# A change to a kernel

A Trainium2 kernel in Tile for eight cores. Each change is traced through the code before it is run; then its result is given, and at the end why.

## The inputs

From the reference program:

~~~python
kernel_name = 'mk_seq_postln_d1_jaxref_r8_444841'
~~~

The reference program's inputs, by name, type and shape, before any split over the cores:

~~~text
L0_attn_x: bfloat16 [4, 1024, 128]
L0_attn_log_A_diag: bfloat16 [128, 16]
L0_attn_B_w: bfloat16 [16, 128]
L0_attn_C_w: bfloat16 [128, 16]
L0_attn_D_vec: bfloat16 [128]
L0_ffn_ln1_w: bfloat16 [128]
L0_ffn_ln1_b: bfloat16 [128]
L0_ffn_ln2_w: bfloat16 [128]
L0_ffn_ln2_b: bfloat16 [128]
L0_ffn_conv_w: bfloat16 [128, 1, 3]
L0_ffn_attn_w: bfloat16 [128, 384]
L0_ffn_proj_w: bfloat16 [128, 128]
L0_ffn_router_w: bfloat16 [128, 4]
L0_ffn_expert_wv: bfloat16 [4, 128, 1024]
L0_ffn_expert_proj: bfloat16 [4, 512, 128]
~~~

## The kernel

This version passes the check below. Parts that the changes do not touch are left out, as marked.

~~~python
import numpy as np
import concourse.bass as bass
import concourse.tile as tile
from concourse import mybir
F32 = mybir.dt.float32
BF = mybir.dt.bfloat16
ALU = mybir.AluOpType
ACTF = mybir.ActivationFunctionType
AX = mybir.AxisListType
EPS = 1e-5
FULL = 31.9
SHIFT = (14.0 * float(np.sqrt(8.0)), -34.0 * float(np.sqrt(8.0)))
S8 = float(1.0 / np.sqrt(8.0))
def input_shard_spec():
    return {"L0_attn_x": (("core_a", "core_b"), None, None)}
def _tables():
    p = np.arange(128)
    ident = np.eye(128, dtype=np.float32)
    l = np.arange(8)
    j = p // 16
    negpow = np.where(l[None] >= j[:, None], -(l[None] - j[:, None]), -1e30).astype(np.float32)
    wscale = -(7 - j)[:, None].astype(np.float32)
# ... lines 23 to 28 left out
    def rope(t):
        fr = t[..., None] * inv
        return [np.cos(fr).reshape(128, -1), np.sin(fr).reshape(128, -1)]
    ck = rope(p[:, None] + 128 * np.arange(8)[None])
    u = np.arange(64)
    bd = (p[:, None] // 8 == np.arange(16)[None]) / 256.0
    dyn = []
    for par in (0, 1):
        msk = np.where(p[:, None] <= 2 * u[None] + par, 3e38, 0.0)
        dyn.append(np.concatenate([msk] + rope(256 * np.arange(4)[None] + 2 * p[:, None] + par) + ck
                                  + [bd, -1.42 - 0.3 * np.log(2.0 * p[:, None] + par + 1.0)], 1))
    return cst, np.stack(dyn).reshape(256, -1).astype(np.float32)
def body(tc, ins, outs, dbg=None):
    nc = tc.nc
    cst_np, dyn_np = _tables()
    V, A, G, T, S = nc.vector, nc.scalar, nc.gpsimd, nc.tensor, nc.sync
# ... lines 45 to 48 left out
    with (
        tc.tile_pool(name="cst", bufs=1) as cp,
        tc.tile_pool(name="work", bufs=2) as wp,
        tc.tile_pool(name="pt", bufs=6) as ppool,
        tc.tile_pool(name="big", bufs=2, space=bass.MemoryType.PSUM) as bigp,
        tc.tile_pool(name="acc", bufs=1, space=bass.MemoryType.PSUM) as accp,
        tc.tile_pool(name="mid", bufs=3, space=bass.MemoryType.PSUM) as midp,
    ):
        def sb(name, shape, dt=F32):
            return cp.tile(shape, dt, name=name)
        def big(name):
            return bigp.tile([128, 1024], F32, name=name, tag="big")
        def mid(name, dt=F32):
            return midp.tile([128, 512 if dt == F32 else 1024], dt, name=name, tag="mid")
        sched = tc.manual_schedule()
        sched.__enter__()
        dma = lambda q, dst, src: q.dma_start(out=dst, in_=src)
        xt = sb("xt", [128, 1024], BF)
        lA = sb("lA", [128, 16], BF)
        Cw = sb("Cw", [128, 16], BF)
        rows = sb("rows", [48, 128], BF)
        rows2 = sb("rows2", [3, 128], BF)
        cst = sb("cst", [128, cst_np.shape[1]])
        convw = sb("convw", [128, 3], BF)
        wqkv = sb("wqkv", [128, 384], BF)
        dyn = sb("dyn", [128, dyn_np.shape[1]])
        projw = sb("projw", [128, 128], BF)
        rtw = sb("rtw", [128, 4], BF)
# ... lines 77 to 79 left out
        dyn_d = nc.inline_tensor(dyn_np, name="dyn_t")
        fold16 = lambda t: t.flatten().rearrange("(g r) -> g r", g=16)
        dma(S, xt[:], x_in[0].rearrange("(c l) d -> c (l d)", l=8))
        dma(A, lA[:], ins["L0_attn_log_A_diag"][:, :])
# ... lines 84 to 105 left out
        def take(n):
            r = cst[:, o[0]:o[0] + n]
            o[0] += n
            return r
        negpow, wscale, d16, negl, d8 = take(8), take(1), take(16), take(8), take(8)
        ident_t = sb("ident", [128, 128])
# ... lines 112 to 122 left out
        V.memset(dec[:, :, 0:1], 0.0)
        hT = sb("hT", [128, 1026])
        V.memset(hT[:, 0:2], 0.0)
        Vst = sb("Vst", [128, 8, 16, 32], BF)
        V.memset(Vst[:, :, :, 16:32], 1.0)
        V.tensor_copy(out=identb[:], in_=ident)
        epsc = sb("epsc", [128, 2])
        G.memset(epsc[:, 0:1], -0.5)
        heat = accp.tile([128, 512], F32, name="heat", tag="O")
        def warmup(n, w=512, heat=heat):
            for _ in range(n):
                T.matmul(heat[:, 0:w], warm[:, 0:128], warm[:, 0:w], start=True, stop=True)
        warmup(5)
        rep = sb("rep", [128, 2, 8, 16], BF)
        V.tensor_copy(out=rep[:, 0], in_=lA[:].unsqueeze(1).to_broadcast([128, 8, 16]))
        G.tensor_copy(out=rep[:, 1], in_=Cw[:].unsqueeze(1).to_broadcast([128, 8, 16]))
        XT = sb("XT", [128, 8, 128], BF)
        ec_ps = mid("ec_ps", BF)
        xTv = [big("xT%d" % h)[:, 0:512].bitcast(BF) for h in range(2)]
        def xt_half(h):
            for l in range(4):
                T.transpose(xTv[h][:, l * 128:(l + 1) * 128], xt[:, (4 * h + l) * 128:(4 * h + l + 1) * 128], identb[:])
            V.tensor_copy(out=XT[:, 4 * h:4 * h + 4].rearrange("p a b -> p (a b)"), in_=xTv[h][:, 0:512])
        xt_half(0)
        warmup(1, 128)
        T.transpose(ec_ps[:, 0:128], rep[:, 0].rearrange("p a b -> p (a b)"), identb[:])
        xt_half(1)
        warmup(1, 256)
        pt_ps = mid("pt_ps", BF)
        T.transpose(pt_ps[:, 0:48], rows[:], identb[0:48, 0:48])
        ET = sb("ET", [128, 128])
# ... lines 154 to 156 left out
        W = sb("W", [128, 128, 16])
        def make_w(q):
            V.tensor_tensor(out=W[:, 32 * q:32 * q + 32], in0=Gf[:, 32 * q:32 * q + 32].unsqueeze(2).to_broadcast([128, 32, 16]),
                            in1=d16.unsqueeze(1).to_broadcast([128, 32, 16]), op=ALU.mult)
        V.tensor_copy(out=Zb[:, 112:128], in_=pt_ps[:, 0:16])
# ... lines 162 to 169 left out
        bt_ps = mid("bt_ps")
        warmup(1, 256)
        for j in range(8):
            T.matmul(bt_ps[:, 0:128], Zb[:, 112 - 16 * j:240 - 16 * j], XT[:, j], start=(j == 0), stop=(j == 7))
        warmup(1)
        def make_dec(q):
            A.copy(out=dec[:, 4 * q:4 * q + 4, 1:128], in_=A8[:, 4 * q:4 * q + 4].unsqueeze(2).to_broadcast([128, 4, 127]))
# ... lines 177 to 187 left out
        CT = sb("CT", [128, 128])
# ... lines 189 to 201 left out
        CA = sb("CA", [128, 16, 8, 8])
        def make_ca(h):
            G.tensor_tensor(out=CA[:, 8 * h:8 * h + 8].rearrange("p g l d -> p (g l) d"),
                            in0=a2[:, 8 * h:8 * h + 8].rearrange("p g l -> p (g l)").unsqueeze(2).to_broadcast([128, 64, 8]),
                            in1=d8.unsqueeze(1).to_broadcast([128, 64, 8]), op=ALU.mult)
        M = sb("M", [128, 8, 128])
        def make_m(l0):
            for l in range(l0, l0 + 4):
                A.activation(M[:, l], ET[:], ACTF.Exp, scale=negpow[:, l:l + 1])
            G.tensor_tensor(out=M[:, l0:l0 + 4], in0=M[:, l0:l0 + 4], in1=CT[:].unsqueeze(1).to_broadcast([128, 4, 128]), op=ALU.mult)
# ... lines 212 to 234 left out
        for i in range(2):
            XK = sb("XK%d" % i, [128, 3, 16, 32], BF)
# ... lines 237 to 250 left out
        GM = sb("GM", [128, 144], BF)
# ... lines 252 to 265 left out
        H = sb("H", [128, 16, 128])
# ... lines 267 to 269 left out
        U = []
        def ustep(q):
            U.append(mid("U%d" % q))
            for k in range(4):
                g = 4 * q + k
                T.matmul(U[q][:, k * 128:(k + 1) * 128], W[:, g * 8:(g + 1) * 8, :].rearrange("p a b -> p (a b)"), Bs, start=True, stop=True)
            V.tensor_tensor_scan(out=H[:, 4 * q:4 * q + 4].rearrange("p a b -> p (a b)"),
                                 data0=dec[:, 4 * q:4 * q + 4].rearrange("p a b -> p (a b)"),
                                 data1=U[q][:], initial=0.0, op0=ALU.mult, op1=ALU.add)
        def hca(q):
            for g in range(4 * q, 4 * q + 4):
                T.matmul(yb[g // 8][:, g % 8 * 64:g % 8 * 64 + 64], H[:, g], CA[:, g].rearrange("p l d -> p (l d)"), start=False, stop=False, skip_group_check=True)
        def skip(b):
            for l in range(8):
                for h in range(2):
                    T.matmul(yv[b][:, :, l, :], XT[:, l], dg[:, h, 64 * b:64 * b + 64], start=(l == 0 and h == 0), stop=False, skip_group_check=True)
        def inchunk(b):
            for l0 in (0, 4):
                T.matmul(yv[b][:, :, l0:l0 + 4, :], Bt, M4[:, 8 * b:8 * b + 8, l0:l0 + 4, :], start=False, stop=(l0 == 4), skip_group_check=True)
# ... lines 289 to 299 left out
        inchunk(1)
        warmup(15)
        st = sb("st", [128, 8, 2, 6])
        mv = sb("mv", [128, 8, 2])
        ysb = sb("ysb", [128, 16, 8, 8])
# ... lines 305 to 307 left out
        for l in range(8):
            V.bn_stats(out=st[:, l, 0], in_=yv[0][:, :, l, :])
        A.copy(out=ysb[:, 0:8].rearrange("p g l d -> p (g l d)"), in_=yb[0][:, 0:512])
        for l in range(8):
            V.bn_stats(out=st[:, l, 1], in_=yv[1][:, :, l, :])
        A.copy(out=ysb[:, 8:16].rearrange("p g l d -> p (g l d)"), in_=yb[1][:, 0:512])
        for l in range(8):
            V.bn_aggr(out=mv[:, l], in_=st[:, l])
        var = sb("var", [128, 2, 8])
        V.tensor_scalar(out=var[:, 0], in0=mv[:, :, 1], scalar1=1.0 + EPS, scalar2=EPS * EPS, op0=ALU.mult, op1=ALU.add)
        V.tensor_scalar(out=var[:, 1], in0=mv[:, :, 1], scalar1=EPS, scalar2=None, op0=ALU.add)
        r = sb("r", [128, 2, 8])
        A.activation(r[:], var[:], ACTF.Sqrt)
        V.reciprocal(out=r[:], in_=r[:])
        mr = sb("mr", [128, 2, 8])
        V.scalar_tensor_tensor(out=mr[:], in0=r[:], scalar=-1.0, in1=mv[:, :, 0].unsqueeze(1).to_broadcast([128, 2, 8]), op0=ALU.mult, op1=ALU.mult)
        h1 = sb("h1", [128, 8, 128])
        ysl = lambda l: ysb[:, :, l, :]
        hd8 = lambda ap: ap.rearrange("p (g d) -> p g d", d=8)
        for l in range(8):
            if l in (1, 4, 6):
# ... lines 329 to 333 left out
        for l in range(8):
            T.transpose(tp[l // 4][:, l % 4 * 128:l % 4 * 128 + 128], h1[:, l], ident)
        warmup(9)
        hTv = hT[:, 2:1026].rearrange("d (c l) -> d l c", l=8)
        def evac(a, h, eng):
            c = slice(32 * a, 32 * a + 32)
            dst, src = hTv[:, 4 * h:4 * h + 4, c], tp[h][:, 0:512].rearrange("d (l c) -> d l c", l=4)[:, :, c]
            if eng is V:
                V.tensor_scalar(out=dst, in0=src, scalar1=lw1, scalar2=lb1, op0=ALU.mult, op1=ALU.add)
            else:
                A.activation(dst, src, ACTF.Identity, scale=lw1, bias=lb1)
# ... lines 345 to 347 left out
        def residual(ls):
            for l in ls:
                G.tensor_scalar(out=hd8(x1[:, l]), in0=ysl(l), scalar1=r[:, 1, l:l + 1], scalar2=mr[:, 1, l:l + 1], op0=ALU.mult, op1=ALU.add)
        def residual_out():
            for a in range(4):
                S.dma_start(out=x1q[:, a, :], in_=x1p[32 * a:32 * a + 32, :, bass.ds(par, 1), :])
        free = [3]
        def need(k):
            while free[0] < k:
                yield
            free[0] -= k
        hd = lambda ap: ap.rearrange("p (h d) -> p h d", d=8)
        bc = lambda ap: ap.unsqueeze(1).to_broadcast([128, 16, 8])
        class Prep:
            def __init__(self, a):
                self.a, self.s0, self.s1 = a, a * 256, a * 256 + 256
                self.XK = XKs[a % 2]
                self.XK2 = self.XK[:, 0:2].rearrange("p b h r -> p (b h) r")
            def wt(self, name, shape, dt=F32):
                return wp.tile(shape, dt, name="%s_%d" % (name, self.a), tag=name)
            def conv_dve(self):
                s0, s1 = self.s0, self.s1
                V.tensor_scalar(out=hc[:, s0:s1], in0=hT[:, s0:s1], scalar1=convf[:, 0:1], scalar2=None, op0=ALU.mult)
                for t in (1, 2):
                    V.scalar_tensor_tensor(out=hc[:, s0:s1], in0=hT[:, s0 + t:s1 + t], scalar=convf[:, t:t + 1], in1=hc[:, s0:s1], op0=ALU.mult, op1=ALU.add)
            def taps_act(self):
                s0, s1 = self.s0, self.s1
                self.tp = [hc[:, s0:s1], self.wt("tap1", [128, 256])[:], self.wt("tap2", [128, 256])[:]]
                for t in range(3):
                    A.activation(self.tp[t], hT[:, s0 + t:s1 + t], ACTF.Copy, scale=convf[:, t:t + 1])
            def taps_pool(self):
                s0, s1 = self.s0, self.s1
                self.tp = [hc[:, s0:s1], self.wt("tap1", [128, 256])[:], self.wt("tap2", [128, 256])[:]]
                for t in range(3):
                    G.tensor_tensor(out=self.tp[t], in0=hT[:, s0 + t:s1 + t], in1=convf[:, t:t + 1].to_broadcast([128, 256]), op=ALU.mult)
            def taps_sum(self):
                G.tensor_add(out=self.tp[0], in0=self.tp[0], in1=self.tp[1])
                G.tensor_add(out=self.tp[0], in0=self.tp[0], in1=self.tp[2])
            def hi(self, copy):
                copy(out=hcb[:, 0, self.s0:self.s1], in_=hc[:, self.s0:self.s1])
            def lo(self, eng):
                eng.tensor_sub(out=hcb[:, 1, self.s0:self.s1], in0=hc[:, self.s0:self.s1], in1=hcb[:, 0, self.s0:self.s1])
            def own(self, copy):
                copy(out=hcq[:, self.a], in_=hcb[:, :, self.s0:self.s1].rearrange("d e (r p) -> d e r p", p=2)[:, :, :, bass.ds(par, 1)])
# ... lines 392 to 404 left out
            def rope_k(self, b):
                a, KQ = self.a, self.KQ
                V.tensor_tensor(out=self.t1[:, b], in0=hd(KQ[b][:, 0:128]), in1=bc(ck4[:, 2 * a + b]), op=ALU.mult)
                V.tensor_tensor(out=self.t2[:, b], in0=hd(KQ[b][:, 128:256]), in1=bc(sk4[:, 2 * a + b]), op=ALU.mult)
            def rope_q(self, b):
                V.tensor_tensor(out=self.u[b][:], in0=hd(self.KQ[b][:, 384:512]), in1=bc((cq4, sq4)[b][:, self.a]), op=ALU.mult)
            def rope(self, b):
                self.rope_k(b)
                self.rope_q(b)
            def v_hi(self):
                for b in (1, 0):
                    A.copy(out=Vst[:, 2 * self.a + b, :, 0:8], in_=self.vv[b])
            def v_lo(self):
                for b in range(2):
                    V.tensor_sub(out=Vst[:, 2 * self.a + b, :, 8:16], in0=self.vv[b], in1=Vst[:, 2 * self.a + b, :, 0:8])
            def k_sum(self, eng):
                eng.tensor_add(out=self.kf[:, 0:2], in0=self.t1[:], in1=self.t2[:])
            def q_sum(self):
                G.tensor_add(out=self.kf[:, 2], in0=self.u[0][:], in1=self.u[1][:])
            def k_hi(self, copy):
                copy(out=self.XK2[:, :, 0:24].rearrange("p x (s d) -> p x s d", d=8)[:, :, 0:3:2],
                     in_=self.kf[:, 0:2].rearrange("p b h d -> p (b h) d").unsqueeze(2).to_broadcast([128, 32, 2, 8]))
            def k_lo(self, eng):
                eng.tensor_sub(out=self.XK2[:, :, 8:16], in0=self.kf[:, 0:2].rearrange("p b h d -> p (b h) d"), in1=self.XK2[:, :, 0:8])
            def q_hi(self):
                G.tensor_copy(out=self.XK[:, 2, :, 0:16].rearrange("p h (s d) -> p h s d", d=8), in_=self.kf[:, 2].unsqueeze(2).to_broadcast([128, 16, 2, 8]))
            def q_lo(self):
                G.tensor_sub(out=self.XK[:, 2, :, 16:24], in0=self.kf[:, 2], in1=self.XK[:, 2, :, 0:8])
            def q_turn(self, kp):
                self.kp = kp
                T.transpose(kp[:, 288:416], self.kf[:, 2].rearrange("p h d -> p (h d)"), ident)
                self.qT = self.wt("qT", [128, 128], BF)
            def q_turned(self, copy):
                copy(out=self.qT[:], in_=self.kp[:, 288:416])
            def moments(self):
                T.matmul(self.kp[:, 144:288], self.qT[:], GM[:], start=True, stop=True)
            def mean2(self):
                self.mu = self.kp[:, 272:288]
                self.mu2 = self.wt("mu2", [128, 16])
                A.activation(self.mu2[:], self.mu, ACTF.Square)
            def power(self):
                pr_ = self.wt("pr", [128, 16, 8])
                V.tensor_tensor(out=pr_[:], in0=hd(self.kp[:, 144:272]), in1=self.kf[:, 2], op=ALU.mult)
                V.tensor_reduce(out=self.n2[:], in_=pr_[:], axis=AX.X, op=ALU.add)
            def shift(self):
                V.tensor_sub(out=self.n2[:], in0=self.n2[:], in1=self.mu2[:])
                V.tensor_scalar(out=self.n2[:], in0=self.n2[:], scalar1=0.0, scalar2=None, op0=ALU.max)
                shi = self.wt("shi", [128, 16], mybir.dt.int32)
                V.tensor_scalar(out=shi[:], in0=self.n2[:].bitcast(mybir.dt.int32), scalar1=0.5, scalar2=float(0x1FBD1DF5), op0=ALU.mult, op1=ALU.add)
                V.scalar_tensor_tensor(out=self.XK[:, 2, :, 24], in0=shi[:].bitcast(F32), scalar=cfew if self.a == 0 else -2.8, in1=self.mu, op0=ALU.mult, op1=ALU.subtract)
            def k_turn(self, kt):
                self.kt = kt
                for m in range(4):
                    for b in range(2):
                        T.transpose(kt[:, m * 256 + b * 128:m * 256 + b * 128 + 128], self.XK[:, b, 4 * m:4 * m + 4, :].rearrange("p h r -> p (h r)"), identb[:])
            def k_stack(self, mh, copy):
                copy(out=Kst[:, mh:mh + 2, self.s0:self.s1], in_=self.kt[:, 256 * mh:256 * mh + 512].rearrange("p (m k) -> p m k", m=2))
            def q_stack_turn(self, qt):
                self.qt = qt
                for m in range(4):
                    T.transpose(qt[:, m * 128:m * 128 + 128], self.XK[:, 2, 4 * m:4 * m + 4, :].rearrange("p h r -> p (h r)"), identb[:])
            def q_stack(self, mh, copy):
                for g in range(4):
                    copy(out=Qbd[32 * g:32 * g + 32, self.a, mh:mh + 2, g], in_=self.qt[32 * g:32 * g + 32, 128 * mh:128 * mh + 256].rearrange("p (m k) -> p m k", m=2))
            def q_blocks(self):
                qs = self.wt("qs", [128, 512], BF)
                V.tensor_copy(out=qs[:], in_=self.qt[:, 0:512])
                for g in range(4):
                    V.tensor_copy(out=Qbd[32 * g:32 * g + 32, self.a, :, g], in_=qs[32 * g:32 * g + 32, :].rearrange("p (m k) -> p m k", m=4))
        def gram(p, kp):
            kb = sb("kb", [128, 2, 128], BF)
            V.tensor_copy(out=kb[:], in_=p.kf[:, 0:2].rearrange("p b h d -> p b (h d)"))
            warmup(2)
            for b in range(2):
                T.matmul(kp[:, 0:128], kb[:, b], kb[:, b], start=(b == 0), stop=(b == 1))
            for b in range(2):
                T.matmul(kp[:, 128:129], kb[:, b], p.XK[:, b, 0, 24:25], start=(b == 0), stop=(b == 1))
        def gram_mask(kp):
            V.tensor_tensor(out=hd(GM[:, 0:128]), in0=hd(kp[:, 0:128]), in1=bd16.unsqueeze(2).to_broadcast([128, 16, 8]), op=ALU.mult)
            V.tensor_scalar(out=GM[:, 128:144], in0=bd16, scalar1=kp[:, 128:129], scalar2=None, op0=ALU.mult)
        def prep_first():
# ... lines 486 to 540 left out
            p.q_stack(2, A.copy)
            st = [{"a": 0, "banks": b} for b in steps(0)]
            phase(st[0])
            q.rope_q(1)
            q.q_sum()
# ... lines 546 to 549 left out
            q.q_turned(V.tensor_copy)
            phase(st[1])
            q.k_hi(A.copy)
            q.q_hi()
# ... lines 554 to 557 left out
            q.power()
            phase(st[2])
            q.shift()
            q.k_turn(mid("kt1", BF))
            phase(None)
            qt1 = mid("qt1", BF)
            q.q_stack_turn(qt1)
# ... lines 565 to 574 left out
            q.q_stack(2, V.tensor_copy)
            phase({"a": 1, "banks": steps(1)[0]})
            G.memset(n2.XK[:, 2, :, 25], SHIFT[1])
            n2.rope_q(0)
# ... lines 579 to 582 left out
            n2.rope_k(1)
            n2.k_sum(G)
            n2.q_turned(V.tensor_copy)
            n2.v_hi()
            n2.v_lo()
            free[0] -= 1
            return n2, n3
        def finish(p):
            p.mean2()
            p.power()
            p.shift()
            free[0] += 1
            yield
            yield from need(1)
            p.k_turn(mid("kt%d" % p.a, BF))
            yield
            for mh in (0, 2):
                p.k_stack(mh, A.copy if p.a == 2 else V.tensor_copy)
            free[0] += 1
            yield from need(1)
            p.q_stack_turn(mid("qt%d" % p.a, BF))
            yield
            if p.a == 2:
                p.q_stack(0, V.tensor_copy)
                p.q_stack(2, V.tensor_copy)
            else:
                p.q_blocks()
            free[0] += 1
        def prep(p):
            a = p.a
            if a == 3:
                yield from need(2)
                p.project([mid("KQ%d_%d" % (a, t)) for t in range(2)])
                yield
                p.rope(0)
                p.rope(1)
                p.v_hi()
                p.v_lo()
                free[0] += 2
                p.k_sum(G)
                p.q_sum()
                yield
            if a == 3:
                yield from need(1)
                p.q_turn(mid("kp%d" % a))
                p.q_turned(V.tensor_copy)
            p.q_hi()
            p.k_hi(G.tensor_copy)
            p.q_lo()
            p.k_lo(G)
            yield
            p.moments()
            yield
            yield from finish(p)
        ob = sb("ob", [128, 4, 128], BF)
        rls = sb("rls", [128, 4, 16])
        okf = sb("okf", [128, 64])
        okb = sb("okb", [128, 64], BF)
        oks = sb("oks", [128, 1])
        flag = sb("flag", [128, 1], BF)
        flags = sb("flags", [128, 8, 1], BF)
        unsafe = sb("unsafe", [1, 1], mybir.dt.int32)
        ev = sb("ev", [128, 4, 8, 128], BF)
        ev2 = sb("ev2", [128, 4, 8, 128], BF)
        ov = out[:, :, :].rearrange("b (a q p) d -> a q b (p d)", a=4, p=2)
        def check_sums(cnt):
            rf = rls[:].rearrange("p a h -> p (a h)")
            G.tensor_scalar(out=okf[:], in0=rf, scalar1=1e-30, scalar2=None, op0=ALU.is_ge)
            G.tensor_scalar(out=okb[:], in0=rf, scalar1=1e30, scalar2=None, op0=ALU.is_le)
            G.tensor_tensor(out=okb[:], in0=okb[:], in1=okf[:], op=ALU.mult)
            yield
            T.matmul(cnt[:, 0:64], ones[:], okb[:], start=True, stop=True)
            yield
            V.tensor_reduce(out=oks[:], in_=cnt[:, 0:64], axis=AX.X, op=ALU.add)
            V.tensor_scalar(out=flag[:], in0=oks[:], scalar1=FULL, scalar2=None, op0=ALU.is_lt)
            yield
        def share(cc, n, dst, src, repeat):
            cc.remote_dma_broadcast_einops(dst, src, remote_sem=cc.sems[n], repeat=repeat)
            cc.wait_inc(cc.sems[n], 16, acquire=[dst])
        def send(cc, a, dst):
            share(cc, a, dst[:, a:a + 1], ob[:, a:a + 1], "R q a d -> S q a R d")
            for i, q in enumerate((S, A) if a >= 2 else (S,)):
                n = 4 if a < 2 else 2
                q.dma_start(out=ov[a][:, n * i:n * i + n], in_=dst[:, a, 2 * n * i:2 * n * i + 2 * n].rearrange("q (b p) d -> q b (p d)", p=2))
        def true_max(a):
            n = 256 * (a + 1)
            mx = wp.tile([128, 16], F32, name="tm%d" % a, tag="tm")
            for h in range(16):
                m, g = h // 4, h % 4
                sp = big("tm%d_%d" % (a, h))
                for k0 in range(0, n, 512):
                    k1 = min(n, k0 + 512)
                    T.matmul(sp[:, k0:k1], Qbd[32 * g:32 * g + 32, a, m, g], Kst[32 * g:32 * g + 32, m, k0:k1], start=True, stop=True)
                V.tensor_tensor(out=sp[:, n - 256:n], in0=sp[:, n - 256:n], in1=mq[:].rearrange("p i k -> p (i k)"), op=ALU.min)
                V.tensor_reduce(out=mx[:, h:h + 1], in_=sp[:, 0:n], axis=AX.X, op=ALU.max)
            V.tensor_scalar(out=Xm[:, :, 26], in0=mx[:], scalar1=-1.0, scalar2=None, op0=ALU.mult)
            V.scalar_tensor_tensor(out=Xm[:, :, 27], in0=mx[:], scalar=-1.0, in1=Xm[:, :, 26], op0=ALU.mult, op1=ALU.subtract)
            qt = mid("tq%d" % a, BF)[:, 0:512]
            for m in range(4):
                T.transpose(qt[:, m * 128:m * 128 + 128], Xm[:, 4 * m:4 * m + 4, :].rearrange("p h r -> p (h r)"), identb[:])
            for g in range(4):
                qv = Qbd[32 * g:32 * g + 32, a, :, g]
                V.tensor_tensor(out=qv, in0=qv, in1=qt[32 * g:32 * g + 32].rearrange("p (m k) -> p m k", m=4), op=ALU.add)
        def true_max_masks():
            V.memset(Xm[:], 0.0)
            V.memset(mq[:, 0], 3e38)
            V.memset(mq[:, 1], -3e38)
            mt = mid("mt", BF)
            T.transpose(mt[:, 0:128], maskb[:], identb[:])
            for i in range(2):
                rows_ = slice(64 * i, 64 * i + 64)
                V.tensor_scalar(out=mq[rows_, i], in0=mt[rows_, 0:128], scalar1=1.5e38, scalar2=2.0, op0=ALU.subtract, op1=ALU.mult)
        def rstd(dst, var):
            V.tensor_scalar(out=dst, in0=var, scalar1=EPS, scalar2=None, op0=ALU.add)
            G.tensor_tensor(out=dst, in0=dst, in1=epsc[:, 0:1], op=ALU.pow)
        def layer_stats(src, nm):
            s6 = wp.tile([128, 6], F32, name="s6" + nm, tag="s6")
            m2 = wp.tile([128, 2], F32, name="m2" + nm, tag="m2")
            rs = wp.tile([128, 1], F32, name="rs" + nm, tag="rs")
            V.bn_stats(out=s6[:], in_=src)
            V.bn_aggr(out=m2[:], in_=s6[:])
            rstd(rs[:], m2[:, 1:2])
            return m2[:, 0:1], rs[:]
        accs, left, got = {}, {}, {}
        def pv(st):
            a, P, banks = st["a"], st["P"], st["banks"]
            fresh = a not in accs
            if fresh:
                accs[a] = accp.tile([128, 512], F32, name="O%d" % a, tag="O")
                left[a] = 16 * (2 * a + 2)
            O = accs[a]
            for b in range(2):
                for m, i, q0, col in banks[b]:
                    w = 128 - q0
                    for g in range(4):
                        h, c = 4 * m + g, col + g * w
                        left[a] -= 1
                        T.matmul(O[q0:128, h * 32:h * 32 + 32], P[:, b, c:c + w], Vst[:, i, h, :],
                                 start=fresh, stop=left[a] == 0, skip_group_check=True)
                        fresh = False
            if left[a] == 0:
                got[a] = norm(a, O)
        def qk(st):
            a, banks = st["a"], st["banks"]
            sp = st["sp"] = big("s%d_%s" % (a, "_".join(str(t) for t in banks[0][0])))
            for b in range(2):
                for m, i, q0, col in banks[b]:
                    w = 128 - q0
                    c0 = b * 512 + col
                    T.matmul(sp[:, c0:c0 + 4 * w].rearrange("p (g k) -> p g k", g=4), Kst[:, m, i * 128:(i + 1) * 128],
                             Qbd[:, a, m, :, q0:128], start=True, stop=True)
        def expo(st):
            a, banks = st["a"], st["banks"]
            sp = st["sp"]
            if st.get("redo"):
                diag(sp[:], st)
            P = st["P"] = ppool.tile([128, 2, 512], BF, name="P%d_%s" % (a, "_".join(str(t) for t in banks[0][0])), tag="P")
            A.activation(P[:].rearrange("p b k -> p (b k)"), sp[:], ACTF.Exp, scale=S8)
        def diag(v, st):
            m, i, q0, col = st["banks"][0][0]
            if i >= 2 * st["a"]:
                w = 128 - q0
                ap = v.rearrange("p (n k) -> p n k", k=w)[:, :, 0:64]
                V.tensor_tensor(out=ap, in0=ap, in1=maskb[:, 0:64].unsqueeze(1).to_broadcast([128, 1024 // w, 64]), op=ALU.min)
        def msk(st):
            diag(st["P"][:].rearrange("p b k -> p (b k)"), st)
        pipe = []
        def phase(new):
            pipe.append(new)
            for fn, st in zip((qk, expo, msk, pv), pipe[::-1]):
                if st is not None:
                    fn(st)
            del pipe[:-3]
        def steps(a):
            d = 2 * a
            out = [[[(m, d, 0, 0)], [(m + 1, d, 0, 0)]] for m in (0, 2)]
            out.append([[(m, d + 1, 64, 0), (m + 1, d + 1, 64, 256)] for m in (0, 2)])
            for m in range(4):
                out += [[[(m, i, 0, 0)], [(m, i + 1, 0, 0)]] for i in range(0, d, 2)]
            return out
        def attn(a):
            for banks in steps(a):
                step(a, banks)
        def norm(a, O):
            O3 = O[:].rearrange("p (h e) -> p h e", e=32)
            rl = rls[:, a]
            V.reciprocal(out=rl, in_=O3[:, :, 16])
            ys = wp.tile([128, 16, 8], F32, name="ys%d" % a, tag="ys")
            V.tensor_reduce(out=ys[:], in_=O3[:, :, 0:16].rearrange("p h (t d) -> p h d t", t=2), axis=AX.X, op=ALU.add)
            V.tensor_tensor(out=ys[:], in0=ys[:], in1=rl.unsqueeze(2).to_broadcast([128, 16, 8]), op=ALU.mult)
            if dbg: dbg("ys%d" % a, ys[:].rearrange("p h d -> p (h d)"))
            return ys
        held = [True]
        def tail(a):
            while a not in got:
                yield
            ys = got[a]
            last = a == 3
            E = V if last else G
            def wt(name, shape, dt=F32):
                return wp.tile(shape, dt, name="%s_%d" % (name, a), tag=name)
            yield from need(1)
            t0 = mid("t0_%d" % a)
            T.transpose(t0[:, 0:128], ys[:].rearrange("p h d -> p (h d)"), ident)
            yield "T0"
            yT = wt("yT", [128, 128])
            V.tensor_copy(out=yT[:], in_=t0[:, 0:128])
            yield "yT"
            T.matmul(t0[:, 128:256], yT[:], projf[:], start=True, stop=True)
            yield "proj"
            x2 = wt("x2", [128, 128])
            V.tensor_add(out=x2[:], in0=t0[:, 128:256], in1=x1q[:, a])
            free[0] += 1
            if dbg: dbg("x2_%d" % a, x2[:])
            mu, rs = layer_stats(x2[:], "a%d" % a)
            yield "x2"
            xs = wt("xs", [128, 128])
            if not last:
                G.tensor_add(out=xs[:], in0=x2[:], in1=x1q[:, a])
            yield
            z = wt("z", [128, 128])
            V.tensor_scalar(out=z[:], in0=x2[:], scalar1=mu, scalar2=rs, op0=ALU.subtract, op1=ALU.mult)
            h2 = wt("h2", [128, 128])
            h2b = wt("h2b", [128, 128], BF)
            G.tensor_mul(out=h2[:], in0=z[:], in1=ln2f[:, 0:128])
            G.tensor_add(out=h2b[:], in0=h2[:], in1=ln2f[:, 128:256])
            if last:
                G.tensor_add(out=xs[:], in0=x2[:], in1=x1q[:, a])
            yield "z"
            yield from need(1)
            t1 = mid("t1_%d" % a)
            T.transpose(t1[:, 0:128], z[:], ident)
            yield "Tz"
            hTt = wt("hTt", [128, 128])
            V.tensor_scalar(out=hTt[:], in0=t1[:, 0:128], scalar1=ln2cf[:, 0:1], scalar2=ln2cf[:, 1:2], op0=ALU.mult, op1=ALU.add)
            yield "hT"
            T.matmul(t1[:, 128:132], hTt[:], rtf[:], start=True, stop=True)
            yield "rt"
            mx = wt("mx", [128, 1])
            V.tensor_reduce(out=mx[:], in_=t1[:, 128:132], axis=AX.X, op=ALU.max)
            mk = wt("mk", [128, 4])
            V.tensor_scalar(out=mk[:], in0=t1[:, 128:132], scalar1=mx[:], scalar2=None, op0=ALU.is_ge)
            free[0] += 1
            hb4 = wt("hb4", [128, 4, 128], BF)
            for e in range(4):
                if last and e % 2:
                    A.activation(hb4[:, e], h2b[:], ACTF.Copy, scale=mk[:, e:e + 1])
                else:
                    V.tensor_scalar(out=hb4[:, e], in0=h2b[:], scalar1=mk[:, e:e + 1], scalar2=None, op0=ALU.mult)
            yield "mk"
            yield from need(1)
            hm_ps = mid("hm%d" % a, BF)
            for e in (0, 2, 1, 3):
                T.transpose(hm_ps[:, e * 128:(e + 1) * 128], hb4[:, e], identb[:])
            yield "hmT"
            hm = wt("hms", [128, 4, 128], BF)
            V.tensor_copy(out=hm[:].rearrange("p e t -> p (e t)"), in_=hm_ps[:, 0:512])
            free[0] += 1
            yield "hm"
            while a == 2 and held:
                yield
            th = wt("th", [128, 512])
            gs = wt("gs", [128, 512])
            ac = wt("ac", [128, 4, 128], BF)
            acf = ac[:].rearrange("p f t -> p (f t)")
            n = 2 if last else 1
            w = 512 // n
            if last:
                g_ps = [big("g%d_%d" % (a, k)) for k in range(2)]
                yield from need(2)
                v_ps = [mid("v%d_%d" % (a, k)) for k in range(2)]
            elif a == 2:
                g_ps, v_ps = [big("g%d" % a)], [big("v%d" % a)]
            else:
                yield from need(2)
                g_ps, v_ps = [mid("g%d" % a)], [mid("v%d" % a)]
            for part in range(2):
                for ft in range(4):
                    f0 = part * 512 + ft * 128
                    dst = (g_ps, v_ps)[part][ft * 128 // w][:, ft * 128 % w:ft * 128 % w + 128]
                    for e in range(4):
                        T.matmul(dst, wv[:, e, f0:f0 + 128], hm[:, e], start=(e == 0), stop=(e == 3))
                    if ft % 2 == 1:
                        yield "gv"[part] + str(ft // 2)
                        if part == 0 and (last or ft == 3):
                            k = ft * 128 // w
                            A.activation(th[:, k * w:k * w + w], g_ps[k][:, 0:w], ACTF.Tanh, scale=0.5)
                            yield "~th%d" % k
                if part == 0:
                    for k in range(n):
                        V.scalar_tensor_tensor(out=gs[:, k * w:k * w + w], in0=th[:, k * w:k * w + w], scalar=1.0, in1=g_ps[k][:, 0:w], op0=ALU.add, op1=ALU.mult)
                    yield "~gs"
            for k in range(n):
                V.scalar_tensor_tensor(out=acf[:, k * w:k * w + w], in0=gs[:, k * w:k * w + w], scalar=0.5, in1=v_ps[k][:, 0:w], op0=ALU.mult, op1=ALU.mult)
            if a != 2:
                free[0] += 2
            yield "ac"
            yield
            if last:
                yield from need(1)
                po = [mid("po%d_0" % a)[:, 0:256], big("po%d_1" % a)[:, 0:256]]
            else:
                yield from need(2)
                po = [mid("po%d_%d" % (a, i))[:, 0:256] for i in range(2)]
            for i in range(2):
                for ft in range(4):
                    T.matmul(po[i], ac[:, ft], ep[:, ft, 2 * i:2 * i + 2].rearrange("p e c -> p (e c)"), start=(ft == 0), stop=(ft == 3))
                yield "~po%d" % i
            yield
            for e in range(4):
                pe_ = po[e // 2][:, e % 2 * 128:e % 2 * 128 + 128]
                if a == 2:
                    sel = wp.tile([128, 128], F32, name="sel%d" % e, tag="sel%d" % e)
                    A.activation(sel[:], pe_, ACTF.Copy, scale=mk[:, e:e + 1])
                    G.tensor_add(out=xs[:], in0=xs[:], in1=sel[:])
                else:
                    V.scalar_tensor_tensor(out=xs[:], in0=pe_, scalar=mk[:, e:e + 1], in1=xs[:], op0=ALU.mult, op1=ALU.add)
                if e % 2:
                    yield "~sel%d" % (e // 2)
            free[0] += 1 if last else 2
            mu, rs = layer_stats(xs[:], "b%d" % a)
            yield "st"
            yield
            V.tensor_scalar(out=ob[:, a], in0=xs[:], scalar1=mu, scalar2=rs, op0=ALU.subtract, op1=ALU.mult)
            yield "~ob"
        def advance(gens, times=1):
            for _ in range(times):
                for g in list(gens):
                    if next(g, "end") == "end":
                        gens.remove(g)
        if True:
            n2, n3 = prep_first()
            pr = [None, None, prep(n2), prep(n3)]
            sched.__exit__(None, None, None)
            gone = set()
            cx = tc.collective(replica_groups=[list(range(8))], shared_outs=[ev[:], flags[:]], sems=5)
            cc = cx.__enter__()
            def tail_send(a):
                yield from tail(a)
                send(cc, a, ev)
            tl = [tail_send(a) for a in range(4)]
            plan = [[], [pr[2]] * 3, [tl[0], pr[3], tl[1]], [tl[0], tl[1], tl[2]]]
            def turn(g):
                while True:
                    at = next(g, "end")
                    if not (at or "").startswith("~"):
                        return at
            def work(gens):
                for g in list(gens):
                    if g in gone or turn(g) == "end":
                        gone.add(g)
                        gens.remove(g)
            for a in range(1, 4):
                while pr[a] is not None and pr[a] not in gone:
                    work([pr[a]])
                bg = list(plan[a])
                for banks in steps(a)[a == 1:]:
                    phase({"a": a, "banks": banks})
                    work(bg)
            for _ in range(40):
                work(bg)
            held.clear()
            two, three = tl[2], tl[3]
            def run(g, *to):
                for label in to:
                    for _ in range(50):
                        if next(g, label) == label:
                            break
                    else:
                        raise AssertionError(label)
            with tc.manual_schedule():
                phase(None)
                phase(None)
                run(two, "g0")
                phase(None)
                run(two, "g1")
                cnt = accp.tile([128, 512], F32, name="cnt", tag="O")
                check = check_sums(cnt)
                heat_up = lambda n: warmup(n, 448, cnt[:, 64:512])
                next(check)
                run(three, "T0")
                heat_up(1)
                run(two, "~th0")
                run(three, "yT")
                run(two, "~gs")
                run(three, "proj")
                run(two, "v0", "v1")
                next(check)
                run(three, "x2")
                run(two, "ac")
                heat_up(2)
                run(three, "z", "Tz")
                next(check)
                run(three, "hT")
                share(cc, 4, flags[:], flag[:], "R q f -> S q R f")
                run(two, "~po0")
                run(three, "rt")
                run(two, "~po1", "~sel0")
                heat_up(2)
                run(three, "mk")
                run(two, "~sel1")
                run(three, "hmT")
                heat_up(1)
                run(three, "hm")
                run(two, "st")
                run(three, "g0", "~th0", "g1", "~th1", "~gs", "v0", "v1", "ac")
                run(two, "end")
                V.tensor_reduce(out=unsafe[:], in_=flags[0:1, :, 0], axis=AX.X, op=ALU.max)
                run(three, "end")
            cx.__exit__(None, None, None)
            bad = nc.values_load(unsafe[0:1, 0:1], min_val=0, max_val=1)
            with tc.If(bad > 0):
                accs.clear(), left.clear(), got.clear(), pipe.clear()
                true_max_masks()
                for a in range(4):
                    true_max(a)
                    for banks in steps(a):
                        phase({"a": a, "banks": banks, "redo": True})
                    for _ in range(3):
                        phase(None)
                    for _ in tail(a):
                        pass
                with tc.collective(replica_groups=[list(range(8))], shared_outs=[ev2[:]], sems=4) as c2:
                    for a in range(4):
                        send(c2, a, ev2)
def kernel(tc, ins, outs):
    body(tc, ins, outs)
~~~

## The check

Each version is built for the chip and then run in the instruction-level simulator with its race detector on. The run must end, and the outputs must be finite and agree with the reference within bounds. A version can fail by a data race, a semaphore race, a deadlock, NaN or inf, wrong values, a read of memory that it has not written, or a refusal by the build. The simulator fills memory that was never written with NaN and refuses most reads of bytes that still belong to an earlier tile. Tile gives a tile its slot at its first write; tiles of one tag take their slots in the order in which the code first writes them, while other ready work may be reordered; a deadlock over slots is found when the kernel is built. The race detector takes semaphore waits and drains, with what follows from them, as order. Queue order serves between TensorE's matmuls and transposes, except in the row-tile case below; on another engine it does not order a compute instruction's write after an earlier compute instruction's read, whatever the distance. It also counts as data races, when nothing orders them, two engines on one PSUM bank and 32-partition quadrant, reads included; two matmuls from different row tiles of one tiling mode into one bank and quadrant; and two Pool instructions in which different Q7 cores both read or both write the same 16 partitions, the cores being counted from each operand's start partition. A wait on an engine's compute instruction covers its earlier compute instructions. Most reads of SBUF or PSUM bytes last written under another tensor's name are refused, padding included.

## Change 1, to the kernel above

~~~diff
--- before.py
+++ after.py
@@ -780,7 +780,9 @@
             last = a == 3
             E = V if last else G
             def wt(name, shape, dt=F32):
-                return wp.tile(shape, dt, name="%s_%d" % (name, a), tag=name)
+                if name in ("th", "gs", "yT", "z", "h2", "hTt", "hb4", "hms", "ac", "mx"):
+                    return wp.tile(shape, dt, name="%s_%d" % (name, a), tag=name)
+                return wp.tile(shape, dt, name="%s_%d" % (name, a), tag="%s_%d" % (name, a), bufs=1)
             yield from need(1)
             t0 = mid("t0_%d" % a)
             T.transpose(t0[:, 0:128], ys[:].rearrange("p h d -> p (h d)"), ident)
@@ -913,7 +915,6 @@
         if True:
             n2, n3 = prep_first()
             pr = [None, None, prep(n2), prep(n3)]
-            sched.__exit__(None, None, None)
             gone = set()
             cx = tc.collective(replica_groups=[list(range(8))], shared_outs=[ev[:], flags[:]], sems=5)
             cc = cx.__enter__()
@@ -950,46 +951,46 @@
                             break
                     else:
                         raise AssertionError(label)
-            with tc.manual_schedule():
-                phase(None)
-                phase(None)
-                run(two, "g0")
-                phase(None)
-                run(two, "g1")
-                cnt = accp.tile([128, 512], F32, name="cnt", tag="O")
-                check = check_sums(cnt)
-                heat_up = lambda n: warmup(n, 448, cnt[:, 64:512])
-                next(check)
-                run(three, "T0")
-                heat_up(1)
-                run(two, "~th0")
-                run(three, "yT")
-                run(two, "~gs")
-                run(three, "proj")
-                run(two, "v0", "v1")
-                next(check)
-                run(three, "x2")
-                run(two, "ac")
-                heat_up(2)
-                run(three, "z", "Tz")
-                next(check)
-                run(three, "hT")
-                share(cc, 4, flags[:], flag[:], "R q f -> S q R f")
-                run(two, "~po0")
-                run(three, "rt")
-                run(two, "~po1", "~sel0")
-                heat_up(2)
-                run(three, "mk")
-                run(two, "~sel1")
-                run(three, "hmT")
-                heat_up(1)
-                run(three, "hm")
-                run(two, "st")
-                run(three, "g0", "~th0", "g1", "~th1", "~gs", "v0", "v1", "ac")
-                run(two, "end")
-                V.tensor_reduce(out=unsafe[:], in_=flags[0:1, :, 0], axis=AX.X, op=ALU.max)
-                run(three, "end")
+            phase(None)
+            phase(None)
+            run(two, "g0")
+            phase(None)
+            run(two, "g1")
+            cnt = accp.tile([128, 512], F32, name="cnt", tag="O")
+            check = check_sums(cnt)
+            heat_up = lambda n: warmup(n, 448, cnt[:, 64:512])
+            next(check)
+            run(three, "T0")
+            heat_up(1)
+            run(two, "~th0")
+            run(three, "yT")
+            run(two, "~gs")
+            run(three, "proj")
+            run(two, "v0", "v1")
+            next(check)
+            run(three, "x2")
+            run(two, "ac")
+            heat_up(2)
+            run(three, "z", "Tz")
+            next(check)
+            run(three, "hT")
+            share(cc, 4, flags[:], flag[:], "R q f -> S q R f")
+            run(two, "~po0")
+            run(three, "rt")
+            run(two, "~po1", "~sel0")
+            heat_up(2)
+            run(three, "mk")
+            run(two, "~sel1")
+            run(three, "hmT")
+            heat_up(1)
+            run(three, "hm")
+            run(two, "st")
+            run(three, "g0", "~th0", "g1", "~th1", "~gs", "v0", "v1", "ac")
+            run(two, "end")
+            V.tensor_reduce(out=unsafe[:], in_=flags[0:1, :, 0], axis=AX.X, op=ALU.max)
+            run(three, "end")
             cx.__exit__(None, None, None)
+            sched.__exit__(None, None, None)
             bad = nc.values_load(unsafe[0:1, 0:1], min_val=0, max_val=1)
             with tc.If(bad > 0):
                 accs.clear(), left.clear(), got.clear(), pipe.clear()
~~~

### Trace

1. Hunks in diff order.
 - Hunk 1: `wt` in `tail` keeps shared tags for ten names. The other names, `x2`, `xs`, `h2b` and `mk`, get one tag per `a` with `bufs=1`. It touches SBUF pool `work` only.
 - Hunk 2: `sched.__exit__` after `prep_first()` goes, so the manual schedule stays open across the attention loop and the opening of the collective.
 - Hunk 3: the inner `with tc.manual_schedule()` goes, its body moves out one level in the same order, and `sched.__exit__` now follows `cx.__exit__`. No operand, bank or index changes.

2. Space for hunk 1. Four names go from two slots to four. `x2` and `xs` are 512 bytes each, `h2b` 256, `mk` 16 before padding. Growth is 2·(512+512+256) = 2560 bytes plus small padding per partition. The total cannot be formed because `_tables`, `project` and the tile declarations of `body` are partly left out. Growth is small against about 208 KiB.

3. What does a fixed order risk? In a fixed order a tile whose slot is taken must not have that slot's last access stand behind its first write on the same engine, or depend on that write or on work queued behind it, otherwise the build finds a cycle. Formerly the loop's instructions could be reordered around this. So `work` tags of two slots, `mid` of three, `big` of two, `pt` of six and `O` of one must be traced through the interleaving.

4. Phase count. `prep_first` calls `phase` five times: three a=0 steps, `None`, and a=1 step 0. The loop runs six a=1 steps (P6 to P11), eleven a=2 steps (P12 to P22) and fifteen a=3 steps (P23 to P37). `pv` comes three calls after `qk`, so `got[0]` is set at P6, `got[1]` at P14, `got[2]` at P25.

5. `big`, `pt`, `O`. In one `phase`, `qk(new)` takes a `big` slot while only the previous step's scores wait for `expo`: two live, two slots. `P` lives from `expo` to `pv`, so three of six. `O` for a+1 is first written by `pv` after `got[a] = norm(a, O)` has issued all reads of the old one. `g2`, `v2` are held by `while a == 2 and held` until the final section, whose order is unchanged. These close.

6. `mid` and the tails in plan[2], with `free` at 3 once prep 2 has ended, in order `tl0, pr3, tl1`.
 - P12: tl0 takes 1 and emits T0; pr3 takes 2 for KQ; free 0.
 - P13: tl0 writes yT; pr3 ropes, `v_lo`, then gives 2.
 - P14: tl0 proj; pr3 takes 1 for kp; tl1 takes 1 for T0; free 0.
 - P15: tl0 x2 gives 1 and writes its first `m2`/`rs`; tl1 yT.
 - P17: tl0 z reads that `m2`; tl1 x2 writes the second pair.
 - P18: tl0 Tz; tl1 xs.
 - P19: tl1 z reads the second pair; pr3 ends.
 - P21: tl0 mk, hb4. P22: tl0 hmT, free 1.
 Each `free[0] +=` stands after the code that reads the tile, for example `p.shift()` before kp's and `x2`'s add before t0's. So the counter is valid for a fixed order too.

7. plan[3], three tails in flight.
 - P23: tl0 hm; tl1 mk and `hb4_1`; free 3.
 - P24: tl0 takes 2, g0; tl1 hmT.
 - P25: tl0 g1; tl1 hm; tl2 T0.
 - P26: tl0 th, gs, v0; tl1 waits in `need(2)`; tl2 writes `yT_2` into the slot of `yT_0`, last read by proj at P14.
 - P28: tl0 ac, gives 2; tl1 takes 2; tl2 x2 writes the third `m2`, whose slot was last read at P17.
 - P30: tl1 th, gs; tl2 z writes `z_2`, `h2_2`; `z_0` was last read by Tz at P18.
 - P32: tl1 ac gives 2; tl2 writes `hTt_2`.
 - P33: tl0 takes 2 for po.
 - P34: tl0 selects and writes the fourth `m2`; tl1 po; tl2 writes `mx_2`, `hb4_2`, with `hb4_0` read at P22.
 - P35: tl1 writes the fifth `m2`; the third was read by `z_2` at P30. tl2 hmT.
 - P36: tl0's `ob` reads the fourth `m2` and it sends; tl2 hm.
 - P37: tl1's `ob`, send and end.
 No third tile on a two-slot tag comes before the last read of the first.

8. Could `free` starve so that `need` never returns? tl0 waits from P30 to P32 while tl1 holds two and tl2 one; tl1 gives back at P32 and needs nothing first. tl0 and tl1 end by P37, and tl2 sits in `held` holding no bank. The later `run` labels therefore meet the state they expect: tl2 before g0, tl3 unstarted.

9. Would the four names of hunk 1 have mattered? `xs` of a=0 lives from P16 to P34, and `xs_2` is written at P29, while `xs_0` and `xs_1` are both live. With two slots that write would sit ahead of their releases. `x2`, `h2b` and `mk` now have a slot for each `a` too, and `mk_0`, live until P34, meets `mk_2` at P34 in its own tag. The per-tail tags remove this cycle.

10. The ten kept names against the long lives: `th_0`, `gs_0` are last read by P28, `ac_0` by po at P33, `hms_0` by v1 at P27. `th_2` and `ac_2` come after P37, `hms_2` at P36. For tail 3, `th_3` follows `th_1`, long read, and `ac_3` follows `ac_1`, read at P34. `ys2` at P25 follows the T0 read of `ys0` at P12, and `ys3` follows `ys1`, read at P14.

11. Final section for `m2`: three's x2 pair is read at "z" before two's "st" writes, and two's `ob` reads before three's "st". That order is that of the passing version.

12. Collective. `cx.__enter__` now runs inside the manual schedule, and `send` for a=0 and a=1 is issued at P36 and P37 in program order, the same on all eight cores. `share` sends, then waits on `cc.sems[n]` with its own n, so no two increments mix. Each core issues its own send before its wait, so no cross-core cycle follows from the lines. How the builder treats a collective opened there the Trainium skill does not say.

13. The redo branch. `sched` has exited before `tc.If`. `tail(a)` there takes tag `x2_0` with one slot, whose earlier tile was last read before the branch. `xs_a` likewise. `sel%d` is untouched.

14. Data races. No operand moved, and waits come from tile accesses, whatever order is fixed. VectorE and ScalarE reads of PSUM keep their tiles, and two live `mid` tiles never share a bank.

15. Weighing. No fault follows from the printed lines. The riskiest new access is the write of `xs_2` while `xs_0` and `xs_1` live, closed by `tag="%s_%d" % (name, a), bufs=1`; next is the fifth `m2` at P35, closed by the read in `z_2` at P30. Residual doubt lies in unseen `project` tags, the space total and the collective inside the manual schedule. The forecast is that it passes.

Verdict before the run: it passes the check (chance of passing: 75 in 100).

### Result

The version passed the check.

## Why change 1 passed

A near version deadlocked:

~~~text
concourse.bass_interp.DeadlockException: Deadlock detected!
Tile xs_2_1414 (needed by I-1415, InstTensorTensor from kernel.py::801) is waiting for a slot of tag 'xs' of pool 'work' (bufs=2); all of that tag's slots are held by xs_0_1044, xs_1_1124.
If the tiles on a line above must be live at the same time, raise bufs= for their tag or give some of them another tag.
Core 0, ins I-1443, InstTensorTensor from kernel.py::807 deadlocked waiting for instruction I-1415, InstTensorTensor from kernel.py::801 to start in instruction I-1443
[cut]
~~~

From that version to this one:

~~~diff
--- before.py
+++ after.py
@@ -781,5 +781,7 @@
             E = V if last else G
             def wt(name, shape, dt=F32):
-                return wp.tile(shape, dt, name="%s_%d" % (name, a), tag=name)
+                if name in ("th", "gs", "yT", "z", "h2", "hTt", "hb4", "hms", "ac", "mx"):
+                    return wp.tile(shape, dt, name="%s_%d" % (name, a), tag=name)
+                return wp.tile(shape, dt, name="%s_%d" % (name, a), tag="%s_%d" % (name, a), bufs=1)
             yield from need(1)
             t0 = mid("t0_%d" % a)
~~~

The tightest place is `xs`. Tail 0 first writes `xs_0` at phase 16 and last reads it in `V.tensor_scalar(out=ob[:, a], in0=xs[:], ...)` at phase 36. `xs_1` runs from 18 to 37. `xs_2` is first written at 29, so three are live together.

The deciding rule, shown by code and message, is this: where the schedule follows code order, a tile's first write may not stand ahead of an access that must come before its slot is released, if that access is queued behind the write on the same engine or depends on the write or on work queued behind it. With one shared tag of two slots, the near version stopped there: `xs_2_1414` waits while `xs_0_1044` and `xs_1_1124` hold both slots of `xs`.

The part of the message shown does not print the whole cycle. Likely, the release of `xs_0` needs `ob`, whose `rs` comes from the `pow` in `rstd`, queued on Pool behind the blocked `G.tensor_add(out=xs[:], ...)`. I-1443, waiting for I-1415, is likely the `h2` multiply on the same queue.

`tag="%s_%d" % (name, a), bufs=1` gives each tail its own `xs` slot, and likewise `x2`, `h2b` and `mk`. The ten names left on shared tags finish with the older tile before a third is written.

On a chip. No chip run of this version is shown, and a pass in the simulator leaves that open.

The trace in hindsight. Step 9 decided it, finding the `xs` overlap and the line that closes it.

Step 9 is false in "lives from P16 to P34": `ob` reads `xs_0` at phase 36.
Step 8 is false in "tl0 waits from P30 to P32 while tl1 holds two and tl2 one": at 30 tail 2 holds none and `free` is 1; it takes one at 31.
Step 12 is false in "`share` sends, then waits": `cc.wait_inc` only announces the count, and later accesses to `dst` wait.

Steps 2 and 15 lean on left-out lines, and step 12 leaves the builder's treatment of the collective open. The pass settles, for build and simulator, the space total, the unseen `project` tags and the collective opened under the manual schedule.

To carry over. When code that interleaves several generators is fixed to program order, count for each shared pool tag how many tiles are live at every first write, following each to its last access, and compare that with `bufs`.
